# Expert phase and output tail: residual base tiles fetched early in bulk, phase-4 SBUF layout reordered, tensor-engine expert loop rotated with table lookups moved ahead

A Trainium2 kernel in raw Bass, reviewed for correctness before it was run.

## The reference

~~~python
import numpy as np
import jax
import jax.numpy as jnp
def _softmax(x, axis=-1):
    return jax.nn.softmax(x, axis=axis)
def _gelu(x):
    return jax.nn.gelu(x, approximate=True)
def _silu(x):
    return jax.nn.silu(x)
def _sigmoid(x):
    return jax.nn.sigmoid(x)
def _layernorm(x, axis=-1, eps=1e-05):
    m = jnp.mean(x, axis=axis, keepdims=True)
    v = jnp.var(x, axis=axis, keepdims=True)
    return (x - m) / jnp.sqrt(v + eps)
def _scatter_add(tgt, idx, src, axis=0):
    return tgt.at[idx].add(src)
def _segment_sum(src, seg, n):
    return jax.ops.segment_sum(src, seg, n)
kernel_name = 'mk_adaln_d1_jaxref_r4_9b2dc8'
def setup_inputs(seed: int=0):
    np.random.seed(seed)
    _w = jnp.asarray
    def _L0_attn_setup():
        import jax, jax.numpy as jnp
        import numpy as np
        import math
        H = 512
        B = 4
        T = 512
        LAYERS = 24
        INDEX = 3
        EPS = 1e-05
        def _layer_norm(x, g, b):
            m = jnp.mean(x, axis=-1, keepdims=True)
            v = jnp.mean((x - m) ** 2, axis=-1, keepdims=True)
            return (x - m) * jax.lax.rsqrt(v + EPS) * g + b
        def _time_shift(x):
            return jnp.pad(x, ((0, 0), (1, 0), (0, 0)))[:, :-1, :]
        def _wkv_run(k, v, tm_first, tm_decay):
            C = k.shape[-1]
            aa = jnp.zeros((C,), k.dtype)
            bb = jnp.zeros((C,), k.dtype)
            pp = jnp.full((C,), -1e+38, k.dtype)
            ww = tm_first + k
            p = jnp.maximum(pp, ww)
            e1 = jnp.exp(pp - p)
            e2 = jnp.exp(ww - p)
            a = e1 * aa + e2 * v
            b = e1 * bb + e2
            return a / b
        key = jax.random.key(seed)
        ks = jax.random.split(key, 9)
        i = jnp.arange(H, dtype=jnp.float32)
        r01 = INDEX / (LAYERS - 1)
        r1pz = 1.0 - INDEX / LAYERS
        tm_decay = -5.0 + 8.0 * (i / (H - 1)) ** (0.7 + 1.3 * r01)
        zigzag = ((jnp.arange(H) + 1) % 3 - 1).astype(jnp.float32) * 0.5
        tm_first = jnp.float32(math.log(0.3)) + zigzag
        xr = i / H
        tm_mk = (xr ** r1pz)[None, None, :]
        tm_mv = tm_mk + 0.3 * r01
        tm_mr = (xr ** (0.5 * r1pz))[None, None, :]
        cm_mk = (xr ** r1pz)[None, None, :]
        cm_mr = (xr ** r1pz)[None, None, :]
        s = 1.0 / math.sqrt(H)
        s4 = 1.0 / math.sqrt(4 * H)
        Wk = jax.random.normal(ks[0], (H, H), jnp.float32) * s
        Wv = jax.random.normal(ks[1], (H, H), jnp.float32) * s
        Wr = jax.random.normal(ks[2], (H, H), jnp.float32) * s
        Wo = jax.random.normal(ks[3], (H, H), jnp.float32) * s
        Wkey = jax.random.normal(ks[4], (4 * H, H), jnp.float32) * s
        Wval = jax.random.normal(ks[5], (H, 4 * H), jnp.float32) * s4
        Wcr = jax.random.normal(ks[6], (H, H), jnp.float32) * s
        x = jax.random.normal(ks[7], (B, T, H), jnp.float32)
        return {'x': x, 'ln1_g': jnp.ones((H,), jnp.float32), 'ln1_b': jnp.zeros((H,), jnp.float32), 'ln2_g': jnp.ones((H,), jnp.float32), 'ln2_b': jnp.zeros((H,), jnp.float32), 'tm_decay': tm_decay, 'tm_first': tm_first, 'tm_mk': tm_mk, 'tm_mv': tm_mv, 'tm_mr': tm_mr, 'Wk': Wk, 'Wv': Wv, 'Wr': Wr, 'Wo': Wo, 'cm_mk': cm_mk, 'cm_mr': cm_mr, 'Wkey': Wkey, 'Wval': Wval, 'Wcr': Wcr}
    _L0_attn_in = _L0_attn_setup()
    def _L0_ffn_setup():
        import jax, jax.numpy as jnp
        import numpy as np
        K_TOP = 2
        key = jax.random.key(seed)
        ks = jax.random.split(key, 6)
        s = 0.02
        B, S, H, D = (4, 256, 512, 256)
        E_SH, E_RT = (2, 16)
        return {'x': jax.random.normal(ks[0], (B, S, H), dtype=jnp.float32), 'Wsh_up': jax.random.normal(ks[1], (E_SH, H, D), dtype=jnp.float32) * s, 'Wsh_down': jax.random.normal(ks[2], (E_SH, D, H), dtype=jnp.float32) * s, 'Wrt_up': jax.random.normal(ks[3], (E_RT, H, D), dtype=jnp.float32) * s, 'Wrt_down': jax.random.normal(ks[4], (E_RT, D, H), dtype=jnp.float32) * s, 'W_router': jax.random.normal(ks[5], (H, E_RT), dtype=jnp.float32) * s}
    _L0_ffn_in = _L0_ffn_setup()
    _L0_c = _w((lambda *s: np.random.randn(*s).astype(np.float32) * 0.05)(4, 512))
    _L0_wmod = _w((lambda *s: np.random.randn(*s).astype(np.float32) * 0.05)(512, 6 * 512) * 512 ** (-0.5))
    _d = {'L0_attn_x': _L0_attn_in['x'], 'L0_attn_ln1_g': _L0_attn_in['ln1_g'], 'L0_attn_ln1_b': _L0_attn_in['ln1_b'], 'L0_attn_ln2_g': _L0_attn_in['ln2_g'], 'L0_attn_ln2_b': _L0_attn_in['ln2_b'], 'L0_attn_tm_decay': _L0_attn_in['tm_decay'], 'L0_attn_tm_first': _L0_attn_in['tm_first'], 'L0_attn_tm_mk': _L0_attn_in['tm_mk'], 'L0_attn_tm_mv': _L0_attn_in['tm_mv'], 'L0_attn_tm_mr': _L0_attn_in['tm_mr'], 'L0_attn_Wk': _L0_attn_in['Wk'], 'L0_attn_Wv': _L0_attn_in['Wv'], 'L0_attn_Wr': _L0_attn_in['Wr'], 'L0_attn_Wo': _L0_attn_in['Wo'], 'L0_attn_cm_mk': _L0_attn_in['cm_mk'], 'L0_attn_cm_mr': _L0_attn_in['cm_mr'], 'L0_attn_Wkey': _L0_attn_in['Wkey'], 'L0_attn_Wval': _L0_attn_in['Wval'], 'L0_attn_Wcr': _L0_attn_in['Wcr'], 'L0_ffn_Wsh_up': _L0_ffn_in['Wsh_up'], 'L0_ffn_Wsh_down': _L0_ffn_in['Wsh_down'], 'L0_ffn_Wrt_up': _L0_ffn_in['Wrt_up'], 'L0_ffn_Wrt_down': _L0_ffn_in['Wrt_down'], 'L0_ffn_W_router': _L0_ffn_in['W_router'], 'L0_c': _L0_c, 'L0_wmod': _L0_wmod}
    _x0 = _d['L0_attn_x']
    _d['L0_attn_x'] = jax.random.normal(jax.random.fold_in(jax.random.key(seed), 1), (4, 512, 512), dtype=_x0.dtype)
    del _x0
    return _d
def reference(L0_attn_x, L0_attn_ln1_g, L0_attn_ln1_b, L0_attn_ln2_g, L0_attn_ln2_b, L0_attn_tm_decay, L0_attn_tm_first, L0_attn_tm_mk, L0_attn_tm_mv, L0_attn_tm_mr, L0_attn_Wk, L0_attn_Wv, L0_attn_Wr, L0_attn_Wo, L0_attn_cm_mk, L0_attn_cm_mr, L0_attn_Wkey, L0_attn_Wval, L0_attn_Wcr, L0_ffn_Wsh_up, L0_ffn_Wsh_down, L0_ffn_Wrt_up, L0_ffn_Wrt_down, L0_ffn_W_router, L0_c, L0_wmod):
    def _L0_attn_ref(x, ln1_g, ln1_b, ln2_g, ln2_b, tm_decay, tm_first, tm_mk, tm_mv, tm_mr, Wk, Wv, Wr, Wo, cm_mk, cm_mr, Wkey, Wval, Wcr):
        import jax, jax.numpy as jnp
        import numpy as np
        import math
        H = 512
        B = 4
        T = 512
        LAYERS = 24
        INDEX = 3
        EPS = 1e-05
        def _layer_norm(x, g, b):
            m = jnp.mean(x, axis=-1, keepdims=True)
            v = jnp.mean((x - m) ** 2, axis=-1, keepdims=True)
            return (x - m) * jax.lax.rsqrt(v + EPS) * g + b
        def _time_shift(x):
            return jnp.pad(x, ((0, 0), (1, 0), (0, 0)))[:, :-1, :]
        def _wkv_run(k, v, tm_first, tm_decay):
            C = k.shape[-1]
            aa = jnp.zeros((C,), k.dtype)
            bb = jnp.zeros((C,), k.dtype)
            pp = jnp.full((C,), -1e+38, k.dtype)
            ww = tm_first + k
            p = jnp.maximum(pp, ww)
            e1 = jnp.exp(pp - p)
            e2 = jnp.exp(ww - p)
            a = e1 * aa + e2 * v
            b = e1 * bb + e2
            return a / b
        h = _layer_norm(x, ln1_g, ln1_b)
        hh = _time_shift(h)
        k = (h * tm_mk + hh * (1 - tm_mk)) @ Wk.T
        v = (h * tm_mv + hh * (1 - tm_mv)) @ Wv.T
        r = (h * tm_mr + hh * (1 - tm_mr)) @ Wr.T
        wkv = _wkv_run(k, v, tm_first, tm_decay)
        x = x + jax.nn.sigmoid(r) * wkv @ Wo.T
        h = _layer_norm(x, ln2_g, ln2_b)
        hh = _time_shift(h)
        kk = (h * cm_mk + hh * (1 - cm_mk)) @ Wkey.T
        kv = jax.nn.silu(kk) @ Wval.T
        sr = jax.nn.sigmoid((h * cm_mr + hh * (1 - cm_mr)) @ Wcr.T)
        x = x + sr * kv
        return x
    def _L0_ffn_ref(x, Wsh_up, Wsh_down, Wrt_up, Wrt_down, W_router):
        import jax, jax.numpy as jnp
        import numpy as np
        K_TOP = 2
        B, S, H = x.shape
        E_rt = Wrt_up.shape[0]
        xt = x.reshape(B * S, H)
        sh_mid = jax.nn.gelu(jnp.einsum('th,ehd->ted', xt, Wsh_up), approximate=False)
        shared_out = jnp.einsum('ted,edh->th', sh_mid, Wsh_down)
        probs = jax.nn.softmax(xt @ W_router, axis=-1)
        top_v, top_i = jax.lax.top_k(probs, K_TOP)
        gate = jnp.sum(jax.nn.one_hot(top_i, E_rt, dtype=xt.dtype) * top_v[..., None], axis=1)
        rt_mid = jax.nn.gelu(jnp.einsum('th,ehd->ted', xt, Wrt_up), approximate=False)
        routed_out = jnp.einsum('ted,edh->th', rt_mid * gate[:, :, None], Wrt_down)
        return (shared_out + routed_out).reshape(B, S, H)
    x = L0_attn_x
    mod = (_silu(L0_c) @ L0_wmod).reshape(L0_c.shape[0], 6, 1, -1)
    sa, ca, ga, sb, cb, gb = (mod[:, 0], mod[:, 1], mod[:, 2], mod[:, 3], mod[:, 4], mod[:, 5])
    ga = (2 * (ga >= 0) - 1) * jnp.maximum(jnp.abs(ga), 0.25)
    gb = (2 * (gb >= 0) - 1) * jnp.maximum(jnp.abs(gb), 0.25)
    h = _layernorm(x, axis=-1) * (1 + ca) + sa
    x = x + ga * _L0_attn_ref(h, L0_attn_ln1_g, L0_attn_ln1_b, L0_attn_ln2_g, L0_attn_ln2_b, L0_attn_tm_decay, L0_attn_tm_first, L0_attn_tm_mk, L0_attn_tm_mv, L0_attn_tm_mr, L0_attn_Wk, L0_attn_Wv, L0_attn_Wr, L0_attn_Wo, L0_attn_cm_mk, L0_attn_cm_mr, L0_attn_Wkey, L0_attn_Wval, L0_attn_Wcr)
    h = _layernorm(x, axis=-1) * (1 + cb) + sb
    x = x + gb * _L0_ffn_ref(h, L0_ffn_Wsh_up, L0_ffn_Wsh_down, L0_ffn_Wrt_up, L0_ffn_Wrt_down, L0_ffn_W_router)
    return x
_drawn_inputs = setup_inputs
def setup_inputs(seed=0):
    import zlib
    import numpy as np
    out = dict(_drawn_inputs(seed))
    spreads = {'L0_attn_ln1_g': (1.0, 0.6),
     'L0_attn_ln1_b': (0.0, 0.637),
     'L0_attn_ln2_g': (1.0, 0.6),
     'L0_attn_ln2_b': (0.0, 0.8)}
    factors = {'L0_attn_tm_mr': 3.006,
     'L0_attn_cm_mr': 4.68,
     'L0_ffn_Wrt_up': 8.0,
     'L0_ffn_Wrt_down': 8.0,
     'L0_ffn_W_router': 8.0,
     'L0_ffn_Wsh_up': 3.254,
     'L0_ffn_Wsh_down': 3.118}
    for name, (base, spread) in spreads.items():
        noise = np.random.default_rng([zlib.crc32(name.encode()), seed]).standard_normal(out[name].shape)
        drawn = base * np.exp(spread * noise) if base else spread * noise
        out[name] = jnp.asarray(drawn.astype(out[name].dtype))
    for name, factor in factors.items():
        out[name] = (out[name] * factor).astype(out[name].dtype)
    return out
~~~

## The kernel before

This version passed the check below.

Parts that the change does not touch are left out, as marked.

~~~python
from contextlib import ExitStack
import concourse.bass as bass
from concourse import mybir
F32 = mybir.dt.float32
F32R = mybir.dt.float32r
BF16 = mybir.dt.bfloat16
I32 = mybir.dt.int32
ALU = mybir.AluOpType
ACT = mybir.ActivationFunctionType
AX = mybir.AxisListType
P = 128
H = 512
KT = H // P
NB = 4
T = 512
TT = T // P
NT = NB * TT
F = 4 * H
MF = F // P
EPS = 1e-5
UNIT = KT * H
HALF = UNIT // 2
NE = 16
NS = NB * T * 2 // P + NE
FULL = NB * T * 2 // P
NSX = NS + 4
RING = 7
BASE = 2
PRE = RING - BASE
AHEAD = 2
NSILU = 4
UNIT_SLOT = [0, 1, 2, 3, 7, 4, 5, 6]
PP0 = -1e38
V_MK, V_MV, V_MR, V_CK, V_CR, V_G1, V_B1, V_G2, V_B2, V_FIRST = range(10)
class Count:
    def __init__(self, sem, step=1):
        self.sem, self.step, self.n = sem, step, 0
    def up(self, ins):
        self.n += 1
        ins.then_inc(self.sem, self.step)
        return self.n
def adaln_block(nc, x_d, c_d, wmod_d, vecs_d, wtm_d, wcm_d, wrt_d, wex_d, out_d):
    top = ExitStack()
    with top:
        def sem(name):
            return top.enter_context(nc.semaphore(name))
        def sbuf(stack, name, shape, dt=F32):
            return stack.enter_context(nc.sbuf_tensor(name, shape, dt))
        def psum(stack, name, shape, dt=F32):
            return stack.enter_context(nc.psum_tensor(name, shape, dt))
        mod_s = nc.dram_tensor("mod_s", (6, NB, H), F32).ap()
        h0_s = nc.dram_tensor("h0_s", (NT, P, H), F32).ap()
        x2_s = nc.dram_tensor("x2_s", (NT, P, H), F32).ap()
        x4_s = nc.dram_tensor("x4_s", (NT, P, H), F32).ap()
        h5_s = nc.dram_tensor("h5_s", (NT, P, H), F32).ap()
        h5T_s = nc.dram_tensor("h5T_s", (NB, P, KT, T), F32).ap()
        base_s = nc.dram_tensor("base_s", (NT, P, H), F32).ap()
        xs_s = nc.dram_tensor("xs_s", (NSX * P, H), F32).ap()
        ys_s = nc.dram_tensor("ys_s", (NSX * P, H), F32).ap()
        sr_s = nc.dram_tensor("sr_s", (NT, P, H), F32).ap()
        xk2_s = nc.dram_tensor("xk2_s", (NB, KT, P, T), F32).ap()
# ... lines 62 to 66 left out
        pos = sbuf(top, "pos", [P, 2, NT], I32)
        tab = sbuf(top, "tab", [1, 2, NSX], I32)
        tend = sbuf(top, "tend", [1, NE + 1], I32)
        zero = sbuf(top, "zero", [P, P])
# ... lines 71 to 139 left out
        ph3 = ExitStack()
        ex_w = sbuf(ph3, "ex_w", [P, RING, 2, UNIT], F32R)
        ht = sbuf(ph3, "ht", [P, 2, KT, T], F32R)
        h5r = sbuf(ph3, "h5r", [P, 2, T])
# ... lines 144 to 146 left out
        gb_bc = sbuf(ph3, "gb_bc", [P, H])
        h5l = sbuf(ph3, "h5l", [P, 4, H])
        lg = sbuf(ph3, "lg", [P, NT, NE])
        pr = sbuf(ph3, "pr", [P, NT, NE])
        oh = sbuf(ph3, "oh", [P, 2, NT, NE])
        tmp = sbuf(ph3, "tmp", [P, NT, NE])
        red = sbuf(ph3, "red", [P, NT])
        red2 = sbuf(ph3, "red2", [P, NT])
        chosen = sbuf(ph3, "chosen", [P, NT, NE], BF16)
        off = sbuf(ph3, "off", [P, NT + 1, NE])
        ntile = sbuf(ph3, "ntile", [P, NE])
        tends = sbuf(ph3, "tends", [P, NE])
        cmp = sbuf(ph3, "cmp", [1, NSX, NE])
        tabf = sbuf(ph3, "tabf", [1, 4, NSX])
        ps3 = ExitStack()
        up_ps = [psum(ps3, f"up_ps{i}", [P, 512]) for i in range(2)]
        dn_ps = [psum(ps3, f"dn_ps{i}", [P, 512]) for i in range(3)]
        pf_ps = psum(ps3, "pf_ps", [P, 2, NT, NE])
        ph3.close()
        ps3.close()
        ph4 = ExitStack()
        ex_w4 = sbuf(ph4, "ex_w4", [P, RING, 2, UNIT], F32R)
        xsb = sbuf(ph4, "xsb", [P, 2, H])
        xsT = sbuf(ph4, "xsT", [P, 2, 2, KT, P], F32R)
        mb = sbuf(ph4, "mb", [P, 2, H // 2])
        mbT = sbuf(ph4, "mbT", [P, 2, 2, 2, P], F32R)
        ysb = sbuf(ph4, "ysb", [P, 2, H])
        g1b = sbuf(ph4, "g1b", [P, 4, H])
        g2b = sbuf(ph4, "g2b", [P, 4, H])
        bsb = sbuf(ph4, "bsb", [P, 4, H])
        gb2 = sbuf(ph4, "gb2", [P, NB, H])
        ps4 = ExitStack()
        xs_ps = [psum(ps4, f"xs_ps{i}", [P, KT, P]) for i in range(2)]
        up4_ps = [psum(ps4, f"up4_ps{i}", [P, 512]) for i in range(2)]
        tm_ps = psum(ps4, "tm_ps", [P, KT, P])
        dn4_ps = [psum(ps4, f"dn4_ps{i}", [P, 512]) for i in range(2)]
        ph4.close()
        ps4.close()
        s_const = sem("s_const")
        s_small = sem("s_small")
        s_wmod = [sem(f"s_wmod{i}") for i in range(6)]
        s_csil = sem("s_csil")
        s_modps = sem("s_modps")
        s_modsb = sem("s_modsb")
        s_modst = sem("s_modst")
        s_stage = [sem("s_stage0"), sem("s_stage1")]
        s_whi = sem("s_whi")
        s_wlo = sem("s_wlo")
        s_x = [sem(f"s_xt{i}") for i in range(TT)]
        s_bc = sem("s_bc")
        s_st1 = sem("s_st1")
        s_rs1 = sem("s_rs1")
# ... lines 199 to 238 left out
        s_midlo = sem("s_midlo")
        s_dn = sem("s_dn")
        s_gsh = sem("s_gsh")
        s_base = sem("s_base")
        s_gb = sem("s_gb")
        s_x4l = [sem("s_x4l0"), sem("s_x4l1")]
        s_basest = [sem("s_basest0"), sem("s_basest1")]
        s_sub = sem("s_sub")
        s_exp = sem("s_exp")
        s_cho = sem("s_cho")
        s_pf = sem("s_pf")
        s_pos = sem("s_pos")
        s_h5l = [sem(f"s_h5l{i}") for i in range(4)]
        s_scat = [sem(f"s_scat{i}") for i in range(4)]
        s_exr = sem("s_exr")
        s_exs = [sem("s_exs0"), sem("s_exs1")]
        s_exd = sem("s_exd")
        s_xs = [sem("s_xs0"), sem("s_xs1")]
        s_tx = sem("s_tx")
        s_txhi = sem("s_txhi")
        s_txlo = sem("s_txlo")
        s_u4 = sem("s_u4")
        s_g4 = sem("s_g4")
        s_tm = sem("s_tm")
        s_tmhi = sem("s_tmhi")
        s_tmlo = sem("s_tmlo")
        s_d4 = sem("s_d4")
        s_y4 = sem("s_y4")
        s_yst = [sem("s_yst0"), sem("s_yst1")]
        s_end = sem("s_end")
        s_gb2 = sem("s_gb2")
        s_o1 = sem("s_o1")
        s_o4 = sem("s_o4")
        s_out = [sem(f"s_out{i}") for i in range(4)]
        s_xkr = [sem("s_xkr0"), sem("s_xkr1")]
        s_xkhi = sem("s_xkhi")
        s_xklo = sem("s_xklo")
        s_kk = sem("s_kk")
        s_silu = sem("s_silu")
        s_sihi = sem("s_sihi")
        s_silo = sem("s_silo")
        s_kv = sem("s_kv")
        s_kvr = sem("s_kvr")
        s_ld = [sem("s_ld0"), sem("s_ld1")]
        s_lds = [sem(f"s_lds{i}") for i in range(TT)]
        s_bc2 = sem("s_bc2")
        s_x3 = sem("s_x3")
        s_gx3 = sem("s_gx3")
        s_x4 = sem("s_x4")
        s_st5 = sem("s_st5")
        s_rs5 = sem("s_rs5")
        s_hcb = sem("s_hcb")
# ... lines 291 to 313 left out
        block = top.enter_context(nc.Block())
        def mm3(pe, out, lhs, rhs, first, last):
            pe.matmul(out, lhs[0], rhs[0], start=first, stop=False)
            pe.matmul(out, lhs[0], rhs[1], start=False, stop=False)
            return pe.matmul(out, lhs[1], rhs[0], start=False, stop=last)
        w_of = {"K": wkv_w[:, 0], "V": wkv_w[:, 1], "R": wro_w[:, 0], "O": wro_w[:, 1], "S": wro_w[:, 2]}
        w_load_order = ["K", "V", "R", "O", "S"]
# ... lines 321 to 329 left out
        def xk_stored(n):
            return 16 * sum(1 for i in range(n) if i % 2 == (n - 1) % 2 and raw_order[i // KT][0] == "X")
        def cm_half(n):
            n -= 10
            return wcm_d[n // 2, :, (n % 2) * HALF:(n % 2 + 1) * HALF]
        def ex_half(n):
            n -= 26
            return wex_d[n // 2, :, (n % 2) * HALF:(n % 2 + 1) * HALF]
        def ring_slot(e):
            return (BASE + e) % RING
        def ex_free():
            last = (NB - 1) * MF
            return [(s_kk, last + 4), (s_kv, last + 4), (s_kk, last + 8), (s_kv, last + 8),
                    (s_kv, last + 12), (s_kk, last + 16), (s_kv, last + 16)]
        def cm_unit(u):
            return cm_w[:, UNIT_SLOT[u]]
        def cm_free():
            return [mm_count("K", NB - 1, 3), mm_count("V", NB - 1, 3), mm_count("R", NB - 1, 3),
                    mm_count("O", NB - 1, 3), mm_count("O", NB - 1, 3)] + 3 * [mm_count("S", NB - 1, 3)]
        def raw_count(s, b, k):
            return raw_order.index((s, b)) * KT + k + 1
        def split_count(s, b, k):
            return split_order.index((s, b)) * KT + k + 1
        def hn_count(kind, b, j):
            return turns.index((kind, b)) * TT + j + 1
        def hT_count(kind, b):
            return (turns.index((kind, b)) + 1) * TT
        def stage_index(s, b):
            return order1.index((s, b))
        def mm_count(s, b, j):
            return order1.index((s, b)) * 4 + j + 1
        def mix_slot(s, b):
            return split_order.index((s, b)) % 2
        def bank_free(eng, s, b, j):
            i = stage_index(s, b)
            if i == 0:
                return
            s0, b0 = order1[i - 1]
            eng.wait_ge(used_by[s0], b0 * 4 + j + 1)
        @block.sync
        def _(sp):
# ... lines 371 to 383 left out
            def load_bc(b):
                if b == 0:
                    sp.wait_ge(s_modst, 32)
                else:
                    sp.wait_ge(s_h0, TT * b)
                sp.dma_start(ca_bc[:, :], mod_s[1, b:b + 1, :].partition_broadcast(P)).then_inc(s_bc, 16)
                sp.dma_start(sa_bc[:, :], mod_s[0, b:b + 1, :].partition_broadcast(P)).then_inc(s_bc, 16)
            def load_half(n, src):
                if n >= 2:
# ... lines 393 to 410 left out
            for i in (0, 1):
                sp.dma_start(mod_s[i], modr[:, i]).then_inc(s_modst, 16)
            load_bc(0)
            for i in range(2, 6):
# ... lines 415 to 455 left out
            for i in range(2, 6):
                sp.dma_start(mod_s[i], modr[:, i]).then_inc(s_modst, 16)
            sp.wait_ge(s_modps, 6)
            for n in (4, 5, 6, 7):
# ... lines 460 to 507 left out
            def load_bc2(b):
                if b:
                    sp.wait_ge(s_h5, TT * b)
                for i, m in enumerate((2, 4, 3)):
                    sp.dma_start(bc2[:, i], mod_s[m, b:b + 1, :].partition_broadcast(P)).then_inc(s_bc2, 16)
            def load_tile(t):
                if t >= NT:
                    return
                if t >= 2:
                    sp.wait_ge(s_x4, t - 1)
# ... lines 518 to 580 left out
            def load_gb(b):
                if b:
                    sp.wait_ge(s_gsh, b * TT)
                sp.dma_start(gb_bc[:, :], mod_s[5, b:b + 1, :].partition_broadcast(P)).then_inc(s_gb, 16)
            def load_x4(t):
                if t >= 2:
                    sp.wait_ge(s_base, t - 1)
                sp.dma_start(x4l[:, t % 2], x4_s[t]).then_inc(s_x4l[t % 2], 16)
            def store_base(t):
                sp.wait_ge(s_base, t + 1)
                sp.dma_start(base_s[t], yb[:, t % 2]).then_inc(s_basest[t % 2], 16)
            def load_h5l(t):
                if t >= 4:
                    sp.wait_ge(s_scat[t % 4], 32 * (t // 4))
                sp.dma_start(h5l[:, t % 4], h5_s[t]).then_inc(s_h5l[t % 4], 16)
            load_gb(0)
            load_x4(0)
            load_x4(1)
            for n in (36, 37):
                load_half(n, ex_half(n))
            for t in range(4):
                load_h5l(t)
            for t in range(NT):
                store_base(t)
                if t + 2 < NT:
                    load_x4(t + 2)
                for n in {0: (8, 9), 1: (10, 11), 4: (12,), 5: (13,), 6: (14,), 7: (15,)}.get(t, ()):
                    load_h5r(n)
                if t < 2:
                    load_half(38 + t, ex_half(38 + t))
                if t % TT == TT - 1 and t + 1 < NT:
                    load_gb(t // TT + 1)
                for n in range(4, 8) if t == 2 * TT - 1 else (t,) if t >= 2 * TT else ():
                    load_h5l(n)
            for i in range(4):
                sp.wait_ge(s_scat[i], 32 * NT // 4)
            for i in range(2):
                sp.wait_ge(s_basest[i], 16 * NT // 2)
            sp.wait_ge(s_zero, 16 * (2 * NSX - FULL))
            sp.wait_ge(s_dn, NT)
            for b in range(NB):
                sp.dma_start(gb2[:, b], mod_s[5, b:b + 1, :].partition_broadcast(P)).then_inc(s_gb2, 16)
            def rows(a, q):
                return a.rearrange("(s p) h -> s p h", p=P)[bass.ds(q, 1)].rearrange("s p h -> (s p) h")
            def load_xs(q, par, wait=None):
                if wait is not None:
                    sp.wait_ge(s_tx, wait)
                sp.dma_start(xsb[:, par], rows(xs_s, q)).then_inc(s_xs[par], 16)
            def store_y(q, par, count):
                sp.wait_ge(s_y4, count)
                sp.dma_start(rows(ys_s, q), ysb[:, par]).then_inc(s_yst[par], 16)
            load_xs(0, 0)
            load_xs(1, 1)
            load_xs(2, 0, 1)
            load_xs(3, 1, 2)
            pairs = sp.value_load(tend[0:1, NE:NE + 1], min_val=NE // 2, max_val=NS // 2)
            with sp.Fori(0, pairs) as i:
                load_xs(i * 2 + 4, 0, i * 2 + 3)
                store_y(i * 2, 0, i * 2 + 1 + AHEAD)
                load_xs(i * 2 + 5, 1, i * 2 + 4)
                store_y(i * 2 + 1, 1, i * 2 + 2 + AHEAD)
            store_y(pairs * 2, 0, pairs * 2 + 1 + AHEAD)
            sp.wait_ge(s_yst[0], pairs * 16 + 32)
            sp.sem_inc(s_end, 1)
            sp.wait_ge(s_yst[1], pairs * 16 + 16)
            sp.sem_inc(s_end, 1)
            def load_base(t):
                if t >= 4:
                    sp.wait_ge(s_o4, t - 3)
                sp.dma_start(bsb[:, t % 4], base_s[t]).then_inc(s_h5l[t % 4], 16)
            for t in range(NT):
                load_base(t)
                if t >= 2:
                    sp.wait_ge(s_o4, t - 1)
                    sp.dma_start(out_d[t - 2], g1b[:, (t - 2) % 4]).then_inc(s_out[(t - 2) % 4], 16)
            for t in (NT - 2, NT - 1):
                sp.wait_ge(s_o4, t + 1)
                sp.dma_start(out_d[t], g1b[:, t % 4]).then_inc(s_out[t % 4], 16)
            for i in range(4):
                sp.wait_ge(s_out[i], 16 * NT // 4)
        @block.tensor
        def _(pe):
            def modulation(i):
                pe.wait_ge(s_wmod[i], 16)
                for k in range(KT):
                    mm = pe.matmul(mm_ps[i % 4][0:NB, :], cT[:, k, :], wmod[:, i, k, :],
                                   start=k == 0, stop=k == KT - 1)
                mm.then_inc(s_modps, 1)
            def turn(kind, b, tiles=range(TT)):
                for j in tiles:
                    n = hn_count(kind, b, j)
                    pe.wait_ge(s_hn, n)
                    if n > 2:
                        pe.wait_ge(s_hT, n - 2)
                    for k in range(KT):
                        mm = pe.transpose(tp_ps[(n - 1) % 2][:, k, :], hn[:, (n - 1) % 2, k * P:(k + 1) * P],
                                          ident[:, :])
# ... lines 678 to 828 left out
            def shared_down(b, tiles=range(TT)):
# ... lines 830 to 832 left out
                for j in tiles:
# ... lines 834 to 838 left out
                    for k in range(KT):
# ... lines 840 to 844 left out
                        mm = mm3(pe, dn_ps[t % 3][:, :], a, w, k == 0, k == KT - 1)
                    mm.then_inc(s_dn, 1)
            def prefix_sums():
                pe.wait_ge(s_cho, 1)
# ... lines 849 to 864 left out
            router(last + 2)
            shared_up(1, [2, 3])
            router(last + 3)
            shared_down(0, [3])
            shared_down(1)
            shared_up(2, [0])
            prefix_sums()
            shared_up(2, [1, 2, 3])
            shared_down(2)
            shared_up(3)
            shared_down(3)
            pe.wait_ge(s_pos, 1)
            pe.wait_ge(s_gsh, NT)
            def turn_x(q, par, xs_count, free_count):
                pe.wait_ge(s_xs[par], xs_count)
                if free_count is not None:
                    pe.wait_ge(s_txhi, free_count)
                    pe.wait_ge(s_txlo, free_count)
                for k in range(KT):
                    mm = pe.transpose(xs_ps[par][:, k, :], xsb[:, par, k * P:(k + 1) * P], ident[:, :])
                mm.then_inc(s_tx, 1)
            def up(q, par, count, free_count):
                e = pe.value_load(tab[0:1, 0, bass.ds(q, 1)], min_val=0, max_val=NE - 1)
                r = pe.value_load(tab[0:1, 1, bass.ds(q, 1)], min_val=0, max_val=RING - 1)
                pe.wait_ge(s_exr, e + 1)
                pe.wait_ge(s_txhi, count)
                pe.wait_ge(s_txlo, count)
                if free_count is not None:
                    pe.wait_ge(s_g4, free_count)
                for k in range(KT):
                    a = [xsT[:, par, i, k, :] for i in range(2)]
                    w = [ex_w[:, bass.ds(r, 1), i, k * (H // 2):(k + 1) * (H // 2)].rearrange("p a c -> p (a c)")
                         for i in range(2)]
                    mm = mm3(pe, up4_ps[par][:, 0:H // 2], a, w, k == 0, k == KT - 1)
                mm.then_inc(s_u4, 1)
            def turn_m(q, par, count, free_count):
                pe.wait_ge(s_g4, count)
                if free_count is not None:
                    pe.wait_ge(s_tmhi, free_count)
                    pe.wait_ge(s_tmlo, free_count)
                for k in range(2):
                    mm = pe.transpose(tm_ps[:, k, :], mb[:, par, k * P:(k + 1) * P], ident[:, :])
                mm.then_inc(s_tm, 1)
            def down(q, par, count, free_count):
                r = pe.value_load(tab[0:1, 1, bass.ds(q, 1)], min_val=0, max_val=RING - 1)
                pe.wait_ge(s_tmhi, count)
                pe.wait_ge(s_tmlo, count)
                pe.wait_ge(s_y4, free_count)
                for k in range(2):
                    a = [mbT[:, par, i, k, :] for i in range(2)]
                    w = [ex_w[:, bass.ds(r, 1), i, HALF + k * H:HALF + (k + 1) * H].rearrange("p a c -> p (a c)")
                         for i in range(2)]
                    mm = mm3(pe, dn4_ps[par][:, :], a, w, k == 0, k == 1)
                mm.then_inc(s_d4, 1)
            turn_x(0, 0, 16, None)
            up(0, 0, 1, None)
            turn_x(1, 1, 16, None)
            turn_m(0, 0, 1, None)
            pairs = pe.value_load(tend[0:1, NE:NE + 1], min_val=NE // 2, max_val=NS // 2)
            with pe.Fori(0, pairs) as i:
                up(i * 2 + 1, 1, i * 2 + 2, i * 2 + 1)
                turn_x(i * 2 + 2, 0, i * 16 + 32, i * 2 + 1)
                down(i * 2, 0, i * 2 + 1, i * 2 + 1)
                turn_m(i * 2 + 1, 1, i * 2 + 2, i * 2 + 1)
                up(i * 2 + 2, 0, i * 2 + 3, i * 2 + 2)
                turn_x(i * 2 + 3, 1, i * 16 + 32, i * 2 + 2)
                down(i * 2 + 1, 1, i * 2 + 2, i * 2 + 2)
                turn_m(i * 2 + 2, 0, i * 2 + 3, i * 2 + 2)
            down(pairs * 2, 0, pairs * 2 + 1, pairs * 2 + 1)
        @block.vector
        def _(dve):
            own = Count(s_dve)
            def done(ins):
                dve.wait_ge(s_dve, own.up(ins))
            dve.memset(hT[:, :, 0:1], 0.0).then_inc(s_const, 1)
            dve.wait_ge(s_csil, 1)
            dve.tensor_tensor(cT[:, :, :], cT[:, :, :], sgc[:, :, :], ALU.mult).then_inc(s_csil, 1)
            def variance(src, st, mv, t, kind, s_out):
                j = t % TT
                if t >= TT:
                    dve.wait_ge(s_out, t - TT + 1)
                    dve.wait_ge(s_hn, hn_count(kind, t // TT - 1, j))
                done(dve.bn_stats(st[:, j], src))
                done(dve.bn_aggr(mv[:, j], st[:, j]))
                dve.tensor_scalar(mv[:, j, 1:2], mv[:, j, 1:2], EPS, None, ALU.add).then_inc(s_out, 1)
            def first_norm_a(b, j):
                t = b * TT + j
                dve.wait_ge(s_x[j], 16 * (b + 1))
                variance(xb[:, j], st1, mv1, t, 1, s_st1)
            def first_norm_b(b, j):
# ... lines 955 to 987 left out
            def mixed(s, b, tiles=range(KT)):
                vec = {"K": V_MK, "V": V_MV, "R": V_MR, "X": V_CK, "S": V_CR}[s]
                for k in tiles:
# ... lines 991 to 999 left out
                    dve.scalar_tensor_tensor(out=raw[:, (n - 1) % 2], in0=dT[:, k, :], scalar=vecs[:, vec, k:k + 1],
                                             in1=hT[:, k, 0:T], op0=ALU.mult, op1=ALU.add).then_inc(s_raw, 1)
            def k_out(b, tiles):
                for m in tiles:
# ... lines 1004 to 1016 left out
            def o_out(b, tiles=range(TT)):
                for j in tiles:
# ... lines 1019 to 1021 left out
                    if b:
                        dve.wait_ge(s_x2st[j], 16 * b)
                        dve.wait_ge(s_hn, hn_count(2, b - 1, j))
                    dve.tensor_tensor(x2b[:, j], mm_ps[j][:, :], h0r[:, t % 2], ALU.add).then_inc(s_x2, 1)
                    dve.wait_ge(s_x2, t + 1)
                    variance(x2b[:, j], st3, mv3, t, 2, s_st3)
# ... lines 1028 to 1127 left out
            def post_c(t):
# ... lines 1129 to 1132 left out
                done(dve.bn_aggr(mv5[:, t % 2], st5[:, t % 2]))
                dve.tensor_scalar(mv5[:, t % 2, 1:2], mv5[:, t % 2, 1:2], EPS, None, ALU.add).then_inc(s_st5, 1)
            def post_d(t):
                dve.wait_ge(s_rs5, t + 1)
# ... lines 1137 to 1169 left out
            def gb_shared(t):
                dve.wait_ge(s_dn, t + 1)
                dve.wait_ge(s_gb, 16 * (t // TT + 1))
                if t >= 2:
                    dve.wait_ge(s_basest[t % 2], 16 * (t // 2))
                dve.tensor_tensor(yb[:, t % 2], dn_ps[t % 3][:, :], gb_bc[:, :], ALU.mult).then_inc(s_gsh, 1)
                dve.wait_ge(s_gsh, t + 1)
                dve.wait_ge(s_x4l[t % 2], 16 * (t // 2 + 1))
                dve.tensor_tensor(yb[:, t % 2], yb[:, t % 2], x4l[:, t % 2], ALU.add).then_inc(s_base, 1)
            def per_token(v):
                return v.rearrange("p (t a) -> p t a", a=1).to_broadcast([P, NT, NE])
# ... lines 1181 to 1200 left out
            def route_c():
                done(dve.scalar_tensor_tensor(out=pr[:, :, :], in0=oh[:, 0], scalar=-2.0, in1=pr[:, :, :],
                                              op0=ALU.mult, op1=ALU.add))
                choose(1)
                dve.tensor_tensor(chosen[:, :, :], oh[:, 0], oh[:, 1], ALU.add).then_inc(s_cho, 1)
            def place_a():
                dve.wait_ge(s_pf, 1)
# ... lines 1208 to 1222 left out
            def place_c():
                for c in range(2):
                    done(dve.tensor_tensor(tmp[:, :, :], off[:, 0:NT, :], oh[:, c], ALU.mult))
                    done(dve.tensor_reduce(red[:, :], tmp[:, :, :], AX.X, ALU.add))
                    done(dve.tensor_copy(pos[:, c, :], red[:, :]))
            def place_d():
                done(dve.tensor_tensor(cmp[:, :, :],
                                       tends[0:1, :].rearrange("p (a e) -> p a e", a=1).to_broadcast([1, NSX, NE]),
                                       sidx[:, :].rearrange("p (s a) -> p s a", a=1).to_broadcast([1, NSX, NE]),
                                       ALU.is_le))
                done(dve.tensor_reduce(tabf[:, 0], cmp[:, :, :], AX.X, ALU.add))
                done(dve.tensor_scalar(tabf[:, 0], tabf[:, 0], float(NE - 1), None, ALU.min))
                done(dve.tensor_copy(tab[:, 0], tabf[:, 0]))
                done(dve.tensor_scalar(tabf[:, 1], tabf[:, 0], float(BASE), None, ALU.add))
                for r in range(RING, NE - 1 + BASE + 1, RING):
                    done(dve.tensor_scalar(tabf[:, 2], tabf[:, 0], float(r - BASE), float(-RING), ALU.is_ge, ALU.mult))
                    done(dve.tensor_tensor(tabf[:, 1], tabf[:, 1], tabf[:, 2], ALU.add))
                done(dve.tensor_copy(tab[:, 1], tabf[:, 1]))
                done(dve.tensor_copy(tend[:, 0:NE], tends[0:1, :]))
                done(dve.tensor_reduce(tabf[:, 3, 0:1], thr2(), AX.X, ALU.add))
                dve.tensor_copy(tend[:, NE:NE + 1], tabf[:, 3, 0:1]).then_inc(s_pos, 1)
            def thr2():
                done(dve.tensor_scalar(tabf[:, 2, :], sidx[:, :], 2.0, 1.0, ALU.mult, ALU.add))
                done(dve.tensor_scalar(tabf[:, 2, :], tabf[:, 2, :], tends[0:1, NE - 1:NE], None, ALU.is_lt))
                return tabf[:, 2, :]
            for j in range(TT):
                post_a(NT - TT + j)
# ... lines 1250 to 1289 left out
            for t in range(3 * TT, NT):
                gb_shared(t)
            def turned_lo(par, count):
                dve.wait_ge(s_txhi, count)
                dve.tensor_tensor(xsT[:, par, 1], xs_ps[par][:, :, :], xsT[:, par, 0].bitcast(F32), ALU.subtract)\
                    .then_inc(s_txlo, 1)
            def turned_mid_lo(par, count):
                dve.wait_ge(s_tmhi, count)
                dve.tensor_tensor(mbT[:, par, 1], tm_ps[:, 0:2, :], mbT[:, par, 0].bitcast(F32), ALU.subtract)\
                    .then_inc(s_tmlo, 1)
            def y_out(par, count, stored):
                dve.wait_ge(s_d4, count)
                if stored is not None:
                    dve.wait_ge(s_yst[par], stored)
                dve.tensor_copy(ysb[:, par], dn4_ps[par][:, :]).then_inc(s_y4, 1)
            dve.sem_inc(s_y4, AHEAD)
            dve.sem_inc(s_yst[1], 16)
            dve.sem_inc(s_yst[0], 16)
            turned_lo(0, 1)
            turned_lo(1, 2)
            turned_mid_lo(0, 1)
            pairs = dve.value_load(tend[0:1, NE:NE + 1], min_val=NE // 2, max_val=NS // 2)
            with dve.Fori(0, pairs) as i:
                turned_lo(0, i * 2 + 3)
                y_out(0, i * 2 + 1, i * 16 + 16)
                turned_mid_lo(1, i * 2 + 2)
                turned_lo(1, i * 2 + 4)
                y_out(1, i * 2 + 2, i * 16 + 16)
                turned_mid_lo(0, i * 2 + 3)
            y_out(0, pairs * 2 + 1, pairs * 16 + 16)
            for t in range(NT):
                b = t // TT
                dve.wait_ge(s_o1, t + 1)
                done(dve.scalar_tensor_tensor(out=g1b[:, t % 4], in0=g2b[:, t % 4], scalar=gates[:, 1, t:t + 1],
                                              in1=g1b[:, t % 4], op0=ALU.mult, op1=ALU.add))
                dve.wait_ge(s_gb2, 16 * NB)
                done(dve.tensor_tensor(g1b[:, t % 4], g1b[:, t % 4], gb2[:, b], ALU.mult))
                dve.wait_ge(s_h5l[t % 4], 16 * (NT // 4 + t // 4 + 1))
                dve.tensor_tensor(g1b[:, t % 4], g1b[:, t % 4], bsb[:, t % 4], ALU.add).then_inc(s_o4, 1)
        @block.scalar
        def _(act):
            act.wait_ge(s_small, 48)
            act.activation(sgc[:, :, :], cT[:, :, :], ACT.Sigmoid).then_inc(s_csil, 1)
            def weight_hi(n):
                act.wait_ge(s_stage[n % 2], 16 * (n // 2 + 1))
                if n < 10:
                    w = w_of[w_load_order[n // 2]]
                elif n >= 26:
                    u = (n - 26) // 2
                    w = ex_w[:, u].rearrange("p i (k c) -> p i k c", c=H)
                    act.wait_ge(*ex_free()[u])
                else:
                    w = cm_unit((n - 10) // 2)
                    act.wait_ge(s_mm, cm_free()[(n - 10) // 2])
                k0 = (n % 2) * KT // 2
                act.activation(w[:, 0, k0:k0 + KT // 2, :], stage[:, n % 2].rearrange("p (k c) -> p k c", c=H),
                               ACT.Copy).then_inc(s_whi, 1)
            def to_hT(kind, b, tiles=range(TT)):
                g, o = (V_G1, V_B1) if kind == 1 else (V_G2, V_B2)
                i = turns.index((kind, b))
# ... lines 1350 to 1507 left out
            def gelu(b, tiles=range(KT)):
                for m in tiles:
# ... lines 1510 to 1515 left out
                    if b >= 2:
                        act.wait_ge(s_dn, (b - 1) * TT)
                    act.activation(mid[:, b % 2, 0, m, :], up_ps[n % 2][:, :], ACT.Copy).then_inc(s_midhi, 1)
            ht_hi(0)
# ... lines 1520 to 1539 left out
            gelu(3)
            def turned_hi(par, count):
                act.wait_ge(s_tx, count)
                act.activation(xsT[:, par, 0], xs_ps[par][:, :, :], ACT.Copy).then_inc(s_txhi, 1)
            def gelu4(par, count):
                act.wait_ge(s_u4, count)
                act.activation(mb[:, par], up4_ps[par][:, 0:H // 2], ACT.Gelu).then_inc(s_g4, 1)
            def turned_mid_hi(par, count):
                act.wait_ge(s_tm, count)
                act.activation(mbT[:, par, 0], tm_ps[:, 0:2, :], ACT.Copy).then_inc(s_tmhi, 1)
            turned_hi(0, 1)
            gelu4(0, 1)
# ... lines 1552 to 1561 left out
            for t in range(NT):
                act.wait_ge(s_scat[t % 4], 32 * (NT // 4 + t // 4 + 1))
                act.activation(g1b[:, t % 4], g1b[:, t % 4], ACT.Copy, scale=gates[:, 0, t:t + 1]).then_inc(s_o1, 1)
        @block.gpsimd
        def _(pool):
# ... lines 1567 to 1590 left out
            def weight_lo(n):
# ... lines 1592 to 1599 left out
                pool.tensor_tensor(w[:, 1, k0:k0 + KT // 2, :], stage[:, n % 2].rearrange("p (k c) -> p k c", c=H),
                                   w[:, 0, k0:k0 + KT // 2, :].bitcast(F32), ALU.subtract).then_inc(s_wlo, 1)
            def rsqrt(rs, mv, b, j, s_in, s_out):
                pool.wait_ge(s_in, b * TT + j + 1)
                pool.tensor_tensor(rs[:, j:j + 1], mv[:, j, 1:2], neghalf[:, :], ALU.pow).then_inc(s_out, 1)
            def h0_out(b, j):
                pool.wait_ge(s_hca, b * TT + j + 1)
                pool.tensor_tensor(xb[:, j], xb[:, j], sa_bc[:, :], ALU.add).then_inc(s_h0, 1)
            def first_norm(b, i):
                if i < TT:
# ... lines 1610 to 1688 left out
            def post(t):
                pool.wait_ge(s_kvr, t + 1)
                pool.wait_ge(s_ld[t % 2], 32 * (t // 2 + 1))
                pool.tensor_tensor(x4b[:, t % TT], x4b[:, t % TT], ld[:, t % 2, 0], ALU.add).then_inc(s_x3, 1)
                pool.wait_ge(s_gx3, t + 1)
                pool.tensor_tensor(x4b[:, t % TT], x4b[:, t % TT], ld[:, t % 2, 1], ALU.add).then_inc(s_x4, 1)
            def post_norm(t):
                pool.wait_ge(s_st5, t + 1)
# ... lines 1697 to 1700 left out
                pool.wait_ge(s_hcb, t + 1)
                pool.tensor_tensor(h5b[:, t % 2], h5b[:, t % 2], bc2[:, 2], ALU.add).then_inc(s_h5, 1)
            def posts(b):
                for i in range(TT + 1):
# ... lines 1705 to 1725 left out
            def scatter(t):
                pool.wait_ge(s_h5l[t % 4], 16 * (t // 4 + 1))
                for c in range(2):
                    pool.indirect_dma_start(xs_s, bass.IndirectOffsetOnAxis(ap=pos[:, c, t:t + 1], axis=0),
                                            h5l[:, t % 4], None).then_inc(s_scat[t % 4], 16)
            ht_lo(0)
            posts(NB - 1)
# ... lines 1733 to 1745 left out
            def expert_split(n):
                e = PRE + n // 2
                pool.wait_ge(s_exs[n % 2], 16 * (n // 2 + 1))
                if n % 2 == 0:
                    if e < RING:
                        pool.wait_ge(s_dn, NT)
                    else:
                        end = pool.value_load(tend[0:1, e - RING:e - RING + 1], min_val=1, max_val=NS)
                        pool.wait_ge(s_d4, end)
                half = slice((n % 2) * HALF, (n % 2 + 1) * HALF)
                hi, lo = (ex_w[:, ring_slot(e), i, half] for i in range(2))
                pool.tensor_tensor(hi, stage[:, n % 2], zero[:, 0:1].to_broadcast([P, HALF]), ALU.add).then_inc(s_exd, 1)
                pool.wait_ge(s_exd, 2 * n + 1)
                pool.tensor_tensor(lo, stage[:, n % 2], hi.bitcast(F32), ALU.subtract).then_inc(s_exd, 1)
# ... lines 1760 to 1770 left out
            for t in range(NT):
                if t >= 4:
                    pool.wait_ge(s_out[t % 4], 16 * (t // 4))
                for c, buf in ((0, g1b), (1, g2b)):
                    pool.indirect_dma_start(buf[:, t % 4], None, ys_s,
                                            bass.IndirectOffsetOnAxis(ap=pos[:, c, t:t + 1], axis=0))\
                        .then_inc(s_scat[t % 4], 16)
def kernel(**inputs):
# ... lines 1779 to 1803 left out
    for name, a in ins.items():
        a = np.ascontiguousarray(a)
        arrays[f"in_{name}"] = a
        args.append(nc.dram_tensor(f"in_{name}", a.shape, mb.dt.from_np(a.dtype), kind="ExternalInput").ap())
    out = nc.dram_tensor("out_0", (16, 128, 512), mb.dt.float32, kind="ExternalOutput").ap()
# ... lines 1809 to 1812 left out
~~~

## The change

The change takes latency off the routed-expert phase and the output tail. All sixteen residual base tiles and the `gb` rows are loaded into SBUF as soon as the shared experts are finished, so the tail only gathers, combines and stores. For this, `bsb` grows to `[P, NT, H]` and moves to the front of the phase-4 layout with `gb2`, where the early loads miss the buffers that the scatters still read. On the tensor engine the expert loop is rotated by one stage, so the expert and ring-slot lookups are issued ahead of the waits and matmuls that need them.

~~~diff
--- before.py
+++ after.py
@@ -164,18 +164,18 @@
         pf_ps = psum(ps3, "pf_ps", [P, 2, NT, NE])
         ph3.close()
         ps3.close()
         ph4 = ExitStack()
-        ex_w4 = sbuf(ph4, "ex_w4", [P, RING, 2, UNIT], F32R)
+        sbuf(ph4, "ex_w4", [P, RING, 2, UNIT], F32R)
+        bsb = sbuf(ph4, "bsb", [P, NT, H])
+        gb2 = sbuf(ph4, "gb2", [P, NB, H])
         xsb = sbuf(ph4, "xsb", [P, 2, H])
         xsT = sbuf(ph4, "xsT", [P, 2, 2, KT, P], F32R)
         mb = sbuf(ph4, "mb", [P, 2, H // 2])
         mbT = sbuf(ph4, "mbT", [P, 2, 2, 2, P], F32R)
         ysb = sbuf(ph4, "ysb", [P, 2, H])
         g1b = sbuf(ph4, "g1b", [P, 4, H])
         g2b = sbuf(ph4, "g2b", [P, 4, H])
-        bsb = sbuf(ph4, "bsb", [P, 4, H])
-        gb2 = sbuf(ph4, "gb2", [P, NB, H])
         ps4 = ExitStack()
         xs_ps = [psum(ps4, f"xs_ps{i}", [P, KT, P]) for i in range(2)]
         up4_ps = [psum(ps4, f"up4_ps{i}", [P, 512]) for i in range(2)]
         tm_ps = psum(ps4, "tm_ps", [P, KT, P])
@@ -265,8 +265,9 @@
         s_d4 = sem("s_d4")
         s_y4 = sem("s_y4")
         s_yst = [sem("s_yst0"), sem("s_yst1")]
         s_end = sem("s_end")
+        s_bsl = sem("s_bsl")
         s_gb2 = sem("s_gb2")
         s_o1 = sem("s_o1")
         s_o4 = sem("s_o4")
         s_out = [sem(f"s_out{i}") for i in range(4)]
@@ -611,16 +612,19 @@
                 if t % TT == TT - 1 and t + 1 < NT:
                     load_gb(t // TT + 1)
                 for n in range(4, 8) if t == 2 * TT - 1 else (t,) if t >= 2 * TT else ():
                     load_h5l(n)
+            for i in range(2):
+                sp.wait_ge(s_basest[i], 16 * NT // 2)
+            sp.wait_ge(s_dn, NT)
+            for b in range(NB):
+                sp.dma_start(bsb[:, b * TT:(b + 1) * TT], base_s[b * TT:(b + 1) * TT].rearrange("t p h -> p t h"))\
+                    .then_inc(s_bsl, 16)
+            for b in range(NB):
+                sp.dma_start(gb2[:, b], mod_s[5, b:b + 1, :].partition_broadcast(P)).then_inc(s_gb2, 16)
             for i in range(4):
                 sp.wait_ge(s_scat[i], 32 * NT // 4)
-            for i in range(2):
-                sp.wait_ge(s_basest[i], 16 * NT // 2)
             sp.wait_ge(s_zero, 16 * (2 * NSX - FULL))
-            sp.wait_ge(s_dn, NT)
-            for b in range(NB):
-                sp.dma_start(gb2[:, b], mod_s[5, b:b + 1, :].partition_broadcast(P)).then_inc(s_gb2, 16)
             def rows(a, q):
                 return a.rearrange("(s p) h -> s p h", p=P)[bass.ds(q, 1)].rearrange("s p h -> (s p) h")
             def load_xs(q, par, wait=None):
                 if wait is not None:
@@ -643,18 +647,9 @@
             sp.wait_ge(s_yst[0], pairs * 16 + 32)
             sp.sem_inc(s_end, 1)
             sp.wait_ge(s_yst[1], pairs * 16 + 16)
             sp.sem_inc(s_end, 1)
-            def load_base(t):
-                if t >= 4:
-                    sp.wait_ge(s_o4, t - 3)
-                sp.dma_start(bsb[:, t % 4], base_s[t]).then_inc(s_h5l[t % 4], 16)
             for t in range(NT):
-                load_base(t)
-                if t >= 2:
-                    sp.wait_ge(s_o4, t - 1)
-                    sp.dma_start(out_d[t - 2], g1b[:, (t - 2) % 4]).then_inc(s_out[(t - 2) % 4], 16)
-            for t in (NT - 2, NT - 1):
                 sp.wait_ge(s_o4, t + 1)
                 sp.dma_start(out_d[t], g1b[:, t % 4]).then_inc(s_out[t % 4], 16)
             for i in range(4):
                 sp.wait_ge(s_out[i], 16 * NT // 4)
@@ -882,11 +877,12 @@
                     pe.wait_ge(s_txlo, free_count)
                 for k in range(KT):
                     mm = pe.transpose(xs_ps[par][:, k, :], xsb[:, par, k * P:(k + 1) * P], ident[:, :])
                 mm.then_inc(s_tx, 1)
-            def up(q, par, count, free_count):
-                e = pe.value_load(tab[0:1, 0, bass.ds(q, 1)], min_val=0, max_val=NE - 1)
-                r = pe.value_load(tab[0:1, 1, bass.ds(q, 1)], min_val=0, max_val=RING - 1)
+            def expert_of(q):
+                return (pe.value_load(tab[0:1, 0, bass.ds(q, 1)], min_val=0, max_val=NE - 1),
+                        pe.value_load(tab[0:1, 1, bass.ds(q, 1)], min_val=0, max_val=RING - 1))
+            def up(e, r, par, count, free_count):
                 pe.wait_ge(s_exr, e + 1)
                 pe.wait_ge(s_txhi, count)
                 pe.wait_ge(s_txlo, count)
                 if free_count is not None:
@@ -904,10 +900,9 @@
                     pe.wait_ge(s_tmlo, free_count)
                 for k in range(2):
                     mm = pe.transpose(tm_ps[:, k, :], mb[:, par, k * P:(k + 1) * P], ident[:, :])
                 mm.then_inc(s_tm, 1)
-            def down(q, par, count, free_count):
-                r = pe.value_load(tab[0:1, 1, bass.ds(q, 1)], min_val=0, max_val=RING - 1)
+            def down(r, par, count, free_count):
                 pe.wait_ge(s_tmhi, count)
                 pe.wait_ge(s_tmlo, count)
                 pe.wait_ge(s_y4, free_count)
                 for k in range(2):
@@ -916,22 +911,30 @@
                          for i in range(2)]
                     mm = mm3(pe, dn4_ps[par][:, :], a, w, k == 0, k == 1)
                 mm.then_inc(s_d4, 1)
             turn_x(0, 0, 16, None)
-            up(0, 0, 1, None)
+            first = expert_of(0)
+            up(*first, 0, 1, None)
             turn_x(1, 1, 16, None)
             turn_m(0, 0, 1, None)
+            second = expert_of(1)
+            up(*second, 1, 2, None)
             pairs = pe.value_load(tend[0:1, NE:NE + 1], min_val=NE // 2, max_val=NS // 2)
             with pe.Fori(0, pairs) as i:
-                up(i * 2 + 1, 1, i * 2 + 2, i * 2 + 1)
                 turn_x(i * 2 + 2, 0, i * 16 + 32, i * 2 + 1)
-                down(i * 2, 0, i * 2 + 1, i * 2 + 1)
+                r0 = pe.value_load(tab[0:1, 1, bass.ds(i * 2, 1)], min_val=0, max_val=RING - 1)
+                e2, r2 = expert_of(i * 2 + 2)
+                down(r0, 0, i * 2 + 1, i * 2 + 1)
                 turn_m(i * 2 + 1, 1, i * 2 + 2, i * 2 + 1)
-                up(i * 2 + 2, 0, i * 2 + 3, i * 2 + 2)
+                up(e2, r2, 0, i * 2 + 3, i * 2 + 1)
                 turn_x(i * 2 + 3, 1, i * 16 + 32, i * 2 + 2)
-                down(i * 2 + 1, 1, i * 2 + 2, i * 2 + 2)
+                r1 = pe.value_load(tab[0:1, 1, bass.ds(i * 2 + 1, 1)], min_val=0, max_val=RING - 1)
+                e3, r3 = expert_of(i * 2 + 3)
+                down(r1, 1, i * 2 + 2, i * 2 + 2)
                 turn_m(i * 2 + 2, 0, i * 2 + 3, i * 2 + 2)
-            down(pairs * 2, 0, pairs * 2 + 1, pairs * 2 + 1)
+                up(e3, r3, 1, i * 2 + 4, i * 2 + 2)
+            r = pe.value_load(tab[0:1, 1, bass.ds(pairs * 2, 1)], min_val=0, max_val=RING - 1)
+            down(r, 0, pairs * 2 + 1, pairs * 2 + 1)
         @block.vector
         def _(dve):
             own = Count(s_dve)
             def done(ins):
@@ -1323,10 +1326,10 @@
                 done(dve.scalar_tensor_tensor(out=g1b[:, t % 4], in0=g2b[:, t % 4], scalar=gates[:, 1, t:t + 1],
                                               in1=g1b[:, t % 4], op0=ALU.mult, op1=ALU.add))
                 dve.wait_ge(s_gb2, 16 * NB)
                 done(dve.tensor_tensor(g1b[:, t % 4], g1b[:, t % 4], gb2[:, b], ALU.mult))
-                dve.wait_ge(s_h5l[t % 4], 16 * (NT // 4 + t // 4 + 1))
-                dve.tensor_tensor(g1b[:, t % 4], g1b[:, t % 4], bsb[:, t % 4], ALU.add).then_inc(s_o4, 1)
+                dve.wait_ge(s_bsl, 16 * NB)
+                dve.tensor_tensor(g1b[:, t % 4], g1b[:, t % 4], bsb[:, t], ALU.add).then_inc(s_o4, 1)
         @block.scalar
         def _(act):
             act.wait_ge(s_small, 48)
             act.activation(sgc[:, :, :], cT[:, :, :], ACT.Sigmoid).then_inc(s_csil, 1)
~~~

## The check

The check is the build for the chip, then a run in the instruction-level simulator with its race detector on. The run must end, and the outputs must be finite and agree with the reference within bounds. The ways it can end:

A. it passes
B. a data race: two accesses to the same memory (SBUF, PSUM or DRAM) that nothing orders, a PSUM bank conflict among them
C. a semaphore race: a wait that different increments can meet, or an increment or clear that is not ordered with a wait and can change what the wait sees
D. deadlock or hang: instructions wait on each other for ever, whether the build finds the cycle, the simulator stops, or the run times out
E. NaN or inf turns up in an output or on the way
F. wrong values: finite, but they differ from the reference by more than the check allows
G. a read of memory that was never written or still holds another tile's data, or an access out of bounds
H. the build refuses the kernel: no space, an operand or instruction that the hardware rules do not allow, or a check of the builder such as low-precision accumulation
I. the chip stops the program with an error

## The review, before the run

**SBUF space.** `ex_w4` is 112 KiB, `bsb` 32, `gb2` 8, `xsb` 4, `xsT` 8, `mb` 2, `mbT` 4, `ysb` 4, `g1b` 8 and `g2b` 8, which makes 190 KiB per partition. Phase 3 holds 112 + 16 (`ht`) + 4 (`h5r`) + 2 + 8 + about 11 of routing scratch, plus three hidden lines. By use these are `mid` (`[P,2,2,KT,T]`, 32 KiB), `x4l` (4) and `yb` (4), giving about 193 KiB, and that already built. Phase 4 stays below it.

**Early `bsb` and `gb2` loads.** They cover offsets 112 to 152 KiB: `ht`, `h5r` and the front of `mid`, or `x4l`/`yb` if those come first.
- `sp.wait_ge(s_dn, NT)` follows every PE read of `ht` and `mid`. PE waited for the splits that read `h5r`, so those reads are covered too.
- `sp.wait_ge(s_basest[i], 16 * NT // 2)` is 128, from eight stores per semaphore. It covers the `base_s` write-then-read and, through `s_base`, the last reads of `x4l` and `yb`.
- `h5l` lies near 174 KiB, so scatters still in flight are not touched.

**Other moved buffers.**
- `xsb` and `xsT` lie over `mid`; `s_dn` and the `turn_x` chain order them.
- `mb`, `mbT` and `ysb` reach over `x4l`, `yb` and `gb_bc`. PE's wait on `s_gsh` alone would not cover the final `yb + x4l` add. `load_xs` is issued after the `s_basest` waits, however, and `s_xs` → PE → `s_u4`/`s_tm`/`s_d4` carries that order to ACT and DVE.
- `g1b` lies over `h5l`. SP still waits for `s_scat` at 128 before `load_xs`, long before `s_end`.
- `g2b` lies over `lg` through `cmp`. Those uses end before `s_pos`, which PE waits for.

**Semaphores.** `s_bsl` gets 4 × 16 = 64 and DVE waits for `16 * NB` = 64. No partial count is waited on, so concurrent completions cannot confuse it. `s_h5l` loses its second use on both sides. `s_out` still gets 64 per slot, and the gather's `16 * (t // 4)` matches. Storing tile t after `s_o4 >= t + 1` is sufficient.

**PE order.** The old stream was tx0 up0 tx1 tm0 | up1 tx2 dn0 tm1 up2 tx3 dn1 tm2. The new one moves up1 before the loop and up(2i+3) to the end of each trip. The sequence is the same except for one additional up(2·pairs+1).
- Its `count` is 2·pairs+2. DVE's `turned_lo(1, i * 2 + 4)` reaches that number on the last trip and itself requires the matching `s_txhi`. Neither depends on the final `down`, so there is no cycle.
- Its `free_count` is 2·pairs, the Gelu that last read `up4_ps[1]`.
- `free_count` 2i+1 for up(2i+2) is exactly the Gelu of tile 2i. `turn_m` has already waited for 2i+2.
- up1 with `None` is the first use of `up4_ps[1]`; PE has waited for `s_gsh` at NT.
- The table index is at most 2·23+3 = 49, below `NSX` = 52. Tiles past the end clamp to expert 15, whose load waits only for `tend[8]` downs.
- The additional result is never read. ACT's needs on `s_u4` do not change, and `gelu4` still follows the `turn_m` that frees `mb`.

**Lookups.** `tab` is final at `s_pos`. `r0`, `r1`, `e2/r2` and `e3/r3` are separate values, and each trip loads them before use. PE goes from ten static lookups to twelve, with three live together inside the loop.

**Shapes and values.** The DMA shapes are `[128, 4, 512]` on both sides, and `bsb[:, t]` matches `base_s[t]`. The arithmetic order is unchanged, so the numerics match the passing version.

**Least trust:** the phase-4 overlays on the hidden phase-3 lines, with the SBUF limit and PE's register demand next.

A 0.87, B 0.04, C 0.01, D 0.02, E 0.005, F 0.01, G 0.01, H 0.03, I 0.005

Forecast: A

## The result

The version passed the check.

## An earlier try

An earlier version of this change failed with a semaphore race:

~~~text
SemaphoreRace: SP (I-878) increments semaphore 190:s_h5l3 from 64 to 80 and is not ordered after Pool (I-9459)'s wait for it >= 64, which can be met by SP (I-871) (incremented it to 64) and also by this update: on hardware the wait may pass after either.
~~~

From that version to this one:

~~~diff
--- before.py
+++ after.py
@@ -260,18 +260,19 @@
         s_u4 = sem("s_u4")
         s_g4 = sem("s_g4")
         s_tm = sem("s_tm")
         s_tmhi = sem("s_tmhi")
         s_tmlo = sem("s_tmlo")
         s_d4 = sem("s_d4")
         s_y4 = sem("s_y4")
         s_yst = [sem("s_yst0"), sem("s_yst1")]
         s_end = sem("s_end")
+        s_bsl = sem("s_bsl")
         s_gb2 = sem("s_gb2")
         s_o1 = sem("s_o1")
         s_o4 = sem("s_o4")
         s_out = [sem(f"s_out{i}") for i in range(4)]
         s_xkr = [sem("s_xkr0"), sem("s_xkr1")]
         s_xkhi = sem("s_xkhi")
         s_xklo = sem("s_xklo")
         s_kk = sem("s_kk")
         s_silu = sem("s_silu")
@@ -611,19 +612,19 @@
                 if t % TT == TT - 1 and t + 1 < NT:
                     load_gb(t // TT + 1)
                 for n in range(4, 8) if t == 2 * TT - 1 else (t,) if t >= 2 * TT else ():
                     load_h5l(n)
             for i in range(2):
                 sp.wait_ge(s_basest[i], 16 * NT // 2)
             sp.wait_ge(s_dn, NT)
             for b in range(NB):
                 sp.dma_start(bsb[:, b * TT:(b + 1) * TT], base_s[b * TT:(b + 1) * TT].rearrange("t p h -> p t h"))\
-                    .then_inc(s_h5l[b], 16)
+                    .then_inc(s_bsl, 16)
             for b in range(NB):
                 sp.dma_start(gb2[:, b], mod_s[5, b:b + 1, :].partition_broadcast(P)).then_inc(s_gb2, 16)
             for i in range(4):
                 sp.wait_ge(s_scat[i], 32 * NT // 4)
             sp.wait_ge(s_zero, 16 * (2 * NSX - FULL))
             def rows(a, q):
                 return a.rearrange("(s p) h -> s p h", p=P)[bass.ds(q, 1)].rearrange("s p h -> (s p) h")
             def load_xs(q, par, wait=None):
                 if wait is not None:
@@ -1320,19 +1321,19 @@
                 turned_mid_lo(0, i * 2 + 3)
             y_out(0, pairs * 2 + 1, pairs * 16 + 16)
             for t in range(NT):
                 b = t // TT
                 dve.wait_ge(s_o1, t + 1)
                 done(dve.scalar_tensor_tensor(out=g1b[:, t % 4], in0=g2b[:, t % 4], scalar=gates[:, 1, t:t + 1],
                                               in1=g1b[:, t % 4], op0=ALU.mult, op1=ALU.add))
                 dve.wait_ge(s_gb2, 16 * NB)
                 done(dve.tensor_tensor(g1b[:, t % 4], g1b[:, t % 4], gb2[:, b], ALU.mult))
-                dve.wait_ge(s_h5l[b], 16 * (NT // 4 + 1))
+                dve.wait_ge(s_bsl, 16 * NB)
                 dve.tensor_tensor(g1b[:, t % 4], g1b[:, t % 4], bsb[:, t], ALU.add).then_inc(s_o4, 1)
         @block.scalar
         def _(act):
             act.wait_ge(s_small, 48)
             act.activation(sgc[:, :, :], cT[:, :, :], ACT.Sigmoid).then_inc(s_csil, 1)
             def weight_hi(n):
                 act.wait_ge(s_stage[n % 2], 16 * (n // 2 + 1))
                 if n < 10:
                     w = w_of[w_load_order[n // 2]]
~~~

## Which parts matter

Each of these was run through the same check:

- the change without its part at lines 615 to 622 (from `for i in range(4):`) of the kernel before: deadlocked ("DeadlockException: Deadlock detected! / simulate(): machine quiescent with 19 timeline(s) still parked — deadlock: /   core 0 I-7313: parked on SemWait { wait: SyncWait { sync_type: semaphore, id: 214, ant_name: Some("s_bsl"), wait_mode: sem_ge_imm, wait_value: Some(64), wait_reg: None }, receive_overhead_ns: 7 }")

## Why

**The new semaphore for the base loads.** The Pool `scatter(t)` waits `pool.wait_ge(s_h5l[t % 4], 16 * (t // 4 + 1))`. Four `load_h5l` DMAs feed each slot, so its last wait is for 64.

In the kernel before, `load_base` reused `s_h5l`. That was safe because SP had already waited `sp.wait_ge(s_scat[i], 32 * NT // 4)`, and those counts need every scatter to have passed its wait. The change issues the base loads above that wait.

The earlier try still counted them on `s_h5l` there, with `.then_inc(s_h5l[b], 16)`. An increment from 64 to 80 was then not ordered after Pool's wait for 64, and the run stopped with the semaphore race printed above. In the part shown, the step from that try to the passing version is only `s_bsl`: its declaration, increments and wait. So the early position alone was not the fault, and neither was sharing alone, since the kernel before shared and passed; sharing the semaphore above the `s_scat` waits was.

**Counts of `s_bsl`.** Four loads of 16 give 64, and `dve.wait_ge(s_bsl, 16 * NB)` waits for 64. No partial count is used.

The run without the SP part bears on this. In code order, the only increments stand in SP's stream before `load_xs`; the only wait stands in DVE's tail loop. With the SP part left out nothing increments `s_bsl`, so DVE parks at 64 and `s_o4` cannot rise for SP's stores. This shows that the loads are needed; it does not test their order.

**Reading `base_s` early.** `sp.wait_ge(s_basest[i], 16 * NT // 2)` is 128, which is eight stores of 16 on each semaphore. It stands above the loads, so every base tile has landed in DRAM. Issuing the loads directly above it would leave the DRAM read unordered with the last two stores, since the earlier ones are ordered through `s_base` (not run).

**SBUF under the early loads.** `ex_w4` is allocated first and takes 112 KiB per partition. `bsb` (32) and `gb2` (8) now follow it, at 112 to 152. Phase 3 keeps `ht` and `h5r` there, then buffers whose lines are left out.
- `sp.wait_ge(s_dn, NT)` comes after PE's last shared-expert matmul.
- The `s_basest` waits come after the last use of `yb` and `x4l`.
- If the left-out lines hold 40 KiB, `h5l` starts near 174, and scatters still reading it are clear of the loads.

In the old layout `bsb` stood after `g1b` and `g2b`. Enlarged there to `[P, NT, H]`, it would have covered 150 to 182 and reached `h5l` on that estimate (not run).

**The rotated PE loop.** The order is the old one with the first `up` of each trip moved to the end of the trip before. `up4_ps[1]` is reused for tile 2i+3 after `free_count` 2i+2, which is the Gelu of tile 2i+1. `up4_ps[0]` is reused for tile 2i+2 after 2i+1, the Gelu of tile 2i.

One `up` is added, for tile 2·pairs+1. Its `count` of 2·pairs+2 is reached on the last trip by `turned_lo(1, i * 2 + 4)`. The table index is at most 49, below 52.

**Not settled.** The added `up` stands before the last `down`, so 2·pairs downs come before it. Past the end its expert is 15, whose load waits `s_d4` for `tend[8]`. If the tile total were odd and experts 9 to 15 owned no tile, `tend[8]` would be 2·pairs+1, and PE would wait on a `down` behind it. The bound `min_val=1` and the 16-tile minimum for `pairs` fit one tile at least per expert, but the lines that build `ntile` are left out. No run shows such a routing. The phase-3 overlay also rests partly on left-out lines.

## On a chip

No run on a chip is shown, so neither the latency gain nor correctness there is measured. The Trainium skill's page "DMA: Bandwidth & Descriptors" says that only the full count on a DMA semaphore means the data has landed; by the code, the new wait at 64 and the moved waits at 128 are full counts. A pass on one set of inputs leaves other routings open, in the simulator as on a chip.

## The review in hindsight

The forecast of A was right. What carried it on the new loads was the line "`s_bsl` gets 4 × 16 = 64 and DVE waits for `16 * NB` = 64. No partial count is waited on". With it came the observation that `s_h5l` "loses its second use on both sides". These are the lines that separate this version from the earlier try, which failed on that second use. The review did not say why a separate semaphore was needed once the loads stood above the `s_scat` waits.

One step was left short: "Tiles past the end clamp to expert 15, whose load waits only for `tend[8]` downs." The word "only" was not checked against the number of downs before the added `up`, which is 2·`pairs`. Comparing the two gives a condition on the routing (an odd tile total with experts 9 to 15 empty) that the review should have stated, even though the run passed. Its "so there is no cycle" holds for the `count` waits that the bullet is about; for the `s_exr` wait it was not shown.

## What to carry to other kernels

When a load is moved earlier, list every wait on the semaphore it increments that earlier increments are meant to meet, and find what orders the load's increment after those waits, or after all the increments that they count; a line now below the load no longer gives that order. If nothing orders it, a semaphore of its own, waited on at the full count, removes that race, as the pair of versions here shows. That settles the semaphore alone: the memory that the moved load reads and overwrites has to be checked anew. A wait on a new semaphore and the increments for it belong together: leaving the loads out ended in a deadlock.
